# A change to a kernel

A Trainium2 kernel in raw Bass. Each change is traced through the code before it is run; then its result is given, and at the end why.

## The inputs

The reference program's inputs, by name, type and shape:

~~~text
x: float32 [4, 256, 256]
ctx_512: float32 [4, 256, 64]
L0_xattn_W0: float32 [8, 64, 32]
L0_xattn_a_self0: float32 [8, 32]
L0_xattn_a_neigh0: float32 [8, 32]
L0_xattn_b0: float32 [8, 32]
L0_xattn_W1: float32 [8, 256, 32]
L0_xattn_a_self1: float32 [8, 32]
L0_xattn_a_neigh1: float32 [8, 32]
L0_xattn_b1: float32 [8, 32]
L0_ffn_gate_w: float32 [16, 256]
L0_ffn_w_gate: float32 [16, 256, 176]
L0_ffn_w_up: float32 [16, 256, 176]
L0_ffn_w_down: float32 [16, 176, 256]
L0_ffn_sw_gate: float32 [256, 352]
L0_ffn_sw_up: float32 [256, 352]
L0_ffn_sw_down: float32 [352, 256]
L1_xattn_Wq: float32 [2048, 256]
L1_xattn_w_kc_q: float32 [16, 128, 192]
L1_xattn_w_kc_kv: float32 [16, 128, 64]
L1_xattn_W_qr: float32 [16, 192, 64]
L1_xattn_W_kr: float32 [16, 64, 64]
L1_xattn_Wo: float32 [256, 2048]
L1_ffn_w13: float32 [1408, 256]
L1_ffn_w2: float32 [256, 704]
L1_ffn_norm_w: float32 [704]
~~~

## The kernel

This version passes the check below. Parts that the changes do not touch are left out, as marked.

~~~python
from contextlib import ExitStack
import numpy as np
import concourse.bass as bass
from concourse import mybir
F32 = mybir.dt.float32
F16 = mybir.dt.float16
BF16 = mybir.dt.bfloat16
U32 = mybir.dt.uint32
ALU = mybir.AluOpType
ACT = mybir.ActivationFunctionType
AX_X = mybir.AxisListType.X
P = 128
# ... lines 13 to 15 left out
TB = S // P
KT = D // P
CD = 64
GH, GO = 8, 32
# ... lines 20 to 29 left out
def build(nc, a, out):
    ctx = ExitStack()
    with ctx:
        def sb(name, shape, dt=F32):
            return ctx.enter_context(nc.sbuf_tensor(name, shape, dt))
        def sem(name):
            return ctx.enter_context(nc.semaphore(name))
# ... lines 37 to 88 left out
        Sm = sb("Sm", [P, 2, TB, GH])
        Ri = sb("Ri", [P, TB, GH])
        rX = at([TB, GH, GO])
# ... lines 92 to 160 left out
        before = place[0]
# ... lines 162 to 197 left out
        q2 = piece([2, HID], BF16)
        yt = piece([2, D])
        weighed = piece([HID])
        is1 = sb("is1", [P, 2])
        is2 = sb("is2", [P, 2])
        fstat = sb("fstat", [P, B, 6])
        fveps = sb("fveps", [P, B, TB])
        fnow = sb("fnow", [P, 6])
        amax1 = sb("amax1", [P, 1])
        amax2 = sb("amax2", [P, 1])
        scl1 = sb("scl1", [P, 1])
        scl2 = sb("scl2", [P, 1])
        ms = sb("ms", [P, 1])
        msq = sb("msq", [P, 1])
        rms = sb("rms", [P, 1])
        unround = sb("unround", [P, 1])
        eout = nc.dram_tensor("eout", (ZROW + 1, D), F32, kind="Internal").ap()
        ld_x = sem("ld_x")
        ld_ctxT = sem("ld_ctxT")
        ld_gat = sem("ld_gat")
        ld_const = sem("ld_const")
        ld_attn = sem("ld_attn")
        ld_ffn0 = sem("ld_ffn0")
        ld_sh = sem("ld_sh")
        ld_w13 = sem("ld_w13")
        ld_kv = sem("ld_kv")
        st_out = [sem(f"st_out{g}") for g in range(2)]
        st_eout = [sem(f"st_eout{g}") for g in range(2)]
        st_z = sem("st_z")
        consts_ready = sem("consts_ready")
        abd_ready = sem("abd_ready")
        wa_mm = sem("wa_mm")
        wa_ready = sem("wa_ready")
        ctxb_ready = sem("ctxb_ready")
        nbrow_mm = sem("nbrow_mm")
        nb_split = sem("nb_split")
# ... lines 234 to 239 stand in the diff
        agg_read = sem("agg_read")
        elu_ready = sem("elu_ready")
        elu_exp = sem("elu_exp")
        h_ready = sem("h_ready")
        veps_ready = sem("veps_ready")
        rstd_ready = sem("rstd_ready")
        u_ready = sem("u_ready")
        leak_done = sem("leak_done")
        e_ready = sem("e_ready")
        exp_done = sem("exp_done")
        et_mm = sem("et_mm")
        et_evac = sem("et_evac")
        agg_mm = sem("agg_mm")
        rows_mm = sem("rows_mm")
        x1_ready = sem("x1_ready")
        xln_ready = sem("xln_ready")
        lnT_mm = sem("lnT_mm")
        lnT_evac = sem("lnT_evac")
        split_ready = sem("split_ready")
        cT_mm = sem("cT_mm")
        cT_evac = sem("cT_evac")
        dT_mm = sem("dT_mm")
        dT_evac = sem("dT_evac")
        nT_mm = sem("nT_mm")
        nT_evac = sem("nT_evac")
        c_mm = sem("c_mm")
        c_evac = sem("c_evac")
        d_mm = sem("d_mm")
        d_evac = sem("d_evac")
        n_mm = sem("n_mm")
        n_evac = sem("n_evac")
        p_mm = sem("p_mm")
        p_evac = sem("p_evac")
        logit_mm = sem("logit_mm")
        route_exp_in = sem("route_exp_in")
        route_exp = sem("route_exp")
# ... lines 276 to 345 left out
        def _(sp):
            sp.sem_inc(st_out[0], 16)
            sp.sem_inc(st_out[1], 16)
            sp.sem_inc(st_eout[0], 16)
            sp.sem_inc(st_eout[1], 16)
# ... lines 351 to 390 left out
            sp.dma_start(nwb[:, :], a["nw"].partition_broadcast(P)).then_inc(ld_w13, 16)
            sp.dma_start(w13f, a["w13T"].rearrange("(k p) n -> p k n", p=P)).then_inc(ld_w13, 16)
            sp.dma_start(w2f[:, 0:5, :], a["w2T"][0:5 * P, :].rearrange("(k p) n -> p k n", p=P),
                         ).then_inc(ld_w13, 16)
            sp.dma_start(w2f[0:HID - 5 * P, 5, :], a["w2T"][5 * P:HID, :]).then_inc(ld_w13, 16)
            sp.wait_ge(disp_mm, 8)
            sp.dma_start(swg[:, :, :], a["swg"].rearrange("(k p) n -> p k n", p=P)).then_inc(ld_sh, 16)
            sp.dma_start(swu[:, :, :], a["swu"].rearrange("(k p) n -> p k n", p=P)).then_inc(ld_sh, 16)
            with sp.Fori(0, E // NW - 1) as i:
                for f in range(NW):
                    sp.wait_ge(exo_ready, i * NW + (f + 1) + 1)
                    sp.dma_start(eout[bass.ds(i * (NW * CAP) + f * CAP, CAP), :], eoS[:, f % 2, :],
                                 ).then_inc(st_eout[f % 2], 16)
                    load_expert(i * NW + (NW + f), f)
            for f in range(NW):
                sp.wait_ge(exo_ready, E - NW + f + 1 + 1)
                sp.dma_start(eout[(E - NW + f) * CAP:(E - NW + f + 1) * CAP, :], eoS[:, f % 2, :],
                             ).then_inc(st_eout[f % 2], 16)
            with sp.Fori(0, B) as b:
                for t in range(TB):
                    sp.wait_ge(f_out, b * TB + (t + 1) + 1)
                    sp.dma_start(out[bass.ds(b * S + t * P, P), :], yt[:, t, :]).then_inc(st_out[t], 16)
            sp.wait_ge(st_out[0], 16 * B + 16)
            sp.wait_ge(st_out[1], 16 * B + 16)
            sp.wait_ge(st_eout[0], 16 * (E // 2) + 16)
            sp.wait_ge(st_eout[1], 16 * (E // 2) + 16)
            sp.wait_ge(st_z, 16)
        @block.tensor
        def _(pe):
            pe.sem_inc(agg_mm, 1)
            pe.sem_inc(et_mm, 1)
            pe.sem_inc(q_mm, 1)
            pe.sem_inc(et2_mm, 1)
            pe.sem_inc(cx_mm, 1)
            pe.sem_inc(exd_mm, 1)
            pe.sem_inc(o_mm, 1)
# ... lines 427 to 432 stand in the diff
                mm = pe.matmul(bank[0][0:CD, 0:16], w0T[:, k, :], abd[:, 0, k, :], start=k == 0, stop=k == 1)
            mm.then_inc(wa_mm, 1)
            for f in range(KT):
                for k in range(KT):
                    mm = pe.matmul(bank[1 + f][:, 0:16], w1T[:, k, f * P:(f + 1) * P], abd[:, 1, k, :],
                                   start=k == 0, stop=k == 1)
            mm.then_inc(wa_mm, 1)
            pe.wait_ge(wa_ready, 13)
            pe.wait_ge(ld_const, 16 * 4)
            def prep(p, k, j):
                l, bb = k // 2, k % 2
                nk = l + 1
                ft = [ctxb[:, bb, :]] if l == 0 else [hT[bb][:, 0, :], hT[bb][:, 1, :]]
                if j == 2:
# ... lines 447 to 456 stand in the diff
                        for i in range(nk):
                            rhs, c = ((was[l][:, i, :], GH), ((w1 if l else w0)[:, i, :], D))[j]
                            mm = pe.matmul(bk[:, t * c:(t + 1) * c], ft[i][:, t * P:(t + 1) * P], rhs,
                                           start=i == 0, stop=i == nk - 1)
                else:
                    for h in (2 * j - 4, 2 * j - 3):
                        mm = pe.matmul(bk[:, (h % 2) * S:(h % 2 + 1) * S], pick[:, h, :], parts[:, :],
                                       start=True, stop=True)
                mm.then_inc(prep_mm, 1)
            def neighbour_rows(p, k):
                l, bb = k // 2, k % 2
                if l == 0:
                    pe.wait_ge(ctxb_ready, p * 2 + (bb + 1))
# ... lines 470 to 476 stand in the diff
                mm.then_inc(nbrow_mm, 1)
            def head_transposes(p, i):
                n = p * 32 + i
                pe.wait_ge(exp_done, p * 64 + (2 * i + 2) + 1)
                pe.wait_ge(et_evac, p * 32 + max(i - 1, 0) + 1)
                for t in range(TB):
                    for m in range(TB):
                        c = m * S + t * P
                        mm = pe.transpose(bank[4 + i % 2][:, c:c + P], Ex[:, i % 2, t, m * P:(m + 1) * P], ident[:, :])
                mm.then_inc(et_mm, 1)
# ... lines 487 to 493 stand in the diff
                for m in range(TB):
                    mm = pe.matmul(bank[6 + k % 2][32 * j:32 * j + 32, (h // 4) * S:(h // 4 + 1) * S],
                                   featS[:, k % 2, m, h * GO:(h + 1) * GO], ETs[:, i % 2, m, :],
# ... lines 497 to 506 stand in the diff
                        mm = pe.transpose(bank[2][:, c:c + P],
                                          rX[:, t, 4 * g:4 * g + 4, :].rearrange("p h o -> p (h o)"), ident[:, :])
                mm.then_inc(sums_mm, 1)
            def to_rows(p, bb):
                pe.wait_ge(h_ready, p * 4 + (bb + 3))
                pe.wait_ge(lnT_evac, p * 2 + bb + 1)
                for t in range(TB):
                    for g in range(KT):
                        c = t * D + g * P
                        mm = pe.transpose(bank[3][:, c:c + P], hT[bb][:, g, t * P:(t + 1) * P], ident[:, :])
                mm.then_inc(rows_mm, 1)
            def ln_transposes(p, bb):
                pe.wait_ge(xln_ready, p * 4 + (2 * bb + 2))
                for k in range(KT):
                    for t in range(TB):
                        c = k * S + t * P
                        mm = pe.transpose(bank[3][:, c:c + P], xln[:, t, k * P:(k + 1) * P], ident[:, :])
                mm.then_inc(lnT_mm, 1)
            with pe.Fori(0, B // 2) as p:
                neighbour_rows(p, 0)
                for j in range(6):
                    prep(p, 0, j)
                for i in range(4 * GH + 1):
                    k, h = i // GH, i % GH
                    if i < 4 * GH:
# ... lines 532 to 538 stand in the diff
                            neighbour_rows(p, k + 1)
                            prep(p, k + 1, 0)
                        if h == 4:
                            prep(p, k + 1, 1)
                        if h == 5:
                            prep(p, k + 1, 2)
                        if h == 6:
                            prep(p, k + 1, 3)
                            prep(p, k + 1, 4)
                        if h == 7:
                            prep(p, k + 1, 5)
                    if k == 3 and h == 4:
                        to_rows(p, 0)
                    if i == 4 * GH:
                        ln_transposes(p, 0)
                to_rows(p, 1)
                ln_transposes(p, 1)
            pe.wait_ge(lnT_evac, B + 1)
            pe.wait_ge(ld_ffn0, 16 * 3)
            for t in range(NT):
                for k in range(KT):
                    mm = pe.matmul(bank[7][:, t * E:(t + 1) * E], xlnT[:, k, t * P:(t + 1) * P], gwT[:, k, :],
                                   start=k == 0, stop=k == 1)
            mm.then_inc(logit_mm, 1)
            pe.wait_ge(ld_attn, 16 * 6)
            for j in range(AJ):
                for h in (2 * j, 2 * j + 1):
                    mm = pe.matmul(bank[j // 2][h % 2 * CD:(h % 2 + 1) * CD, j % 2 * AQ:(j % 2 + 1) * AQ],
                                   krT[:, h, :], qrT[:, h, :], start=True, stop=True, tile_position=(0, h % 2 * CD))
                if j % 2 == 1:
                    mm.then_inc(cT_mm, 1)
            pe.wait_ge(sel_ready, 1)
            mm = pe.matmul(bank[6][:, 0:P], upper[:, :], selb[:, :, :].rearrange("p t e -> p (t e)"),
                           start=True, stop=True)
            for k in range(1, NT):
                mm = pe.matmul(bank[6][:, k * E:P], onesb[:, :], selb[:, 0:NT - k, :].rearrange("p t e -> p (t e)"),
                               start=False, stop=True, skip_group_check=True)
# ... lines 576 to 846 left out
        def _(act):
            act.sem_inc(prep_act, 1)
            act.sem_inc(sums_evac, 1)
            act.sem_inc(elu_exp, 1)
            act.sem_inc(et_evac, 1)
            act.sem_inc(lnT_evac, 1)
            act.sem_inc(exo_ready, 1)
            act.sem_inc(q_evac, 1)
            act.sem_inc(ex2_ready, 1)
            act.sem_inc(et2_act, 1)
            act.sem_inc(exp_done, 1)
            act.sem_inc(f_q2, 1)
            act.sem_inc(f_q2T, 1)
            def prep_copy(p, k, j):
                act.wait_ge(prep_mm, p * 24 + (6 * k + j + 1) + 1)
                if j == 1:
                    act.wait_ge(agg_mm, p * 32 + max(8 * (k - 1), 0) + 1)
                    dst = featS[:, k % 2, :, :].rearrange("p t d -> p (t d)")
                else:
                    act.wait_ge(leak_done, p * 64 + max(16 * (k - 1), 0) + 1)
                    dst = NB[:, k % 2, 2 * j - 4:2 * j - 2, :].rearrange("p h s -> p (h s)")
                act.activation(dst, bank[j % 4][:, :], ACT.Copy).then_inc(prep_act, 1)
            with act.Fori(0, B // 2) as p:
                act.wait_ge(ld_ctxT, 16)
                act.wait_ge(prep_mm, p * 24 + 1)
                for bb in range(2):
                    act.activation(ctxb[:, bb, :], ctxT[:, bass.ds(p * (2 * S) + bb * S, S)],
                                   ACT.Copy).then_inc(ctxb_ready, 1)
                for j in (1, 3):
                    prep_copy(p, 0, j)
                for i in range(4 * GH + 1):
                    k, h = i // GH, i % GH
                    if i < 4 * GH:
                        act.wait_ge(et_mm, p * 32 + max(i - 1, 0) + 1)
                        for t in range(TB):
                            act.wait_ge(e_ready, p * 64 + (2 * i + t + 1))
                            act.activation(Ex[:, i % 2, t, :], L[:, i % 2, t, :], ACT.Exp,
                                           bias=M[:, i % 2, t:t + 1], scale=-1.0,
                                           accum_out=Sm[:, k % 2, t, h:h + 1]).then_inc(exp_done, 1)
                    if i > 0:
                        act.wait_ge(et_mm, p * 32 + i + 1)
# ... lines 888 to 895 stand in the diff
                    if (h == 2 and i > 2) or i == 4 * GH:
# ... lines 897 to 904 stand in the diff
                        act.wait_ge(lnT_mm, p * 2 + 1)
                        act.activation(xlnT[:, :, bass.ds(p * (2 * S), S)],
                                       bank[3][:, :].rearrange("p (k s) -> p k s", k=KT),
                                       ACT.Copy).then_inc(lnT_evac, 1)
                act.wait_ge(lnT_mm, p * 2 + 2)
                act.activation(xlnT[:, :, bass.ds(p * (2 * S) + S, S)],
                               bank[3][:, :].rearrange("p (k s) -> p k s", k=KT), ACT.Copy).then_inc(lnT_evac, 1)
            act.wait_ge(route_exp_in, 1)
            act.activation(prob[:, :, :], prob[:, :, :], ACT.Exp).then_inc(route_exp, 1)
            for q in range(4):
                act.wait_ge(cT_mm, q + 1)
                act.activation(cT[:, 2 * q:2 * q + 2, :].rearrange("p j q -> p (j q)"), bank[q][:, 0:2 * AQ],
                               ACT.Copy).then_inc(cT_evac, 1)
            for q in range(4):
                act.wait_ge(c_mm, q + 1)
                act.activation(cQ[:, 2 * q:2 * q + 2, :, :].rearrange("p j t c -> p (j t c)"),
                               bank[(4, 5, 0, 1)[q]][0:96, :], ACT.Copy).then_inc(c_evac, 1)
            for q in range(2):
                act.wait_ge(dT_mm, q + 1)
                act.activation(dT[:, 4 * q:4 * q + 4, :].rearrange("p j k -> p (j k)"), bank[2 + q][:, :],
                               ACT.Copy).then_inc(dT_evac, 1)
            for q in range(2):
                act.wait_ge(d_mm, q + 1)
                act.activation(dK[:, 4 * q:4 * q + 4, :].rearrange("p j c -> p (j c)"), bank[4 + q][:, :],
                               ACT.Copy).then_inc(d_evac, 1)
            for q in range(4):
                act.wait_ge(nT_mm, q + 1)
                act.activation(nT[:, 2 * q:2 * q + 2, :].rearrange("p j d -> p (j d)"), bank[q][:, :],
                               ACT.Copy).then_inc(nT_evac, 1)
            for q in range(4):
                act.wait_ge(p_mm, q + 1)
                act.activation(Pw[:, 2 * q:2 * q + 2, :].rearrange("p j d -> p (j d)"), bank[4 + q % 2][:, :],
                               ACT.Copy).then_inc(p_evac, 1)
            for q in range(4):
                act.wait_ge(n_mm, q + 1)
                src = bank[q][:, :].rearrange("p (j t c) -> p t j c", j=2, t=2)
# ... lines 941 to 1080 left out
        def _(dve):
            dve.sem_inc(prep_dve, 1)
            dve.sem_inc(agg_read, 1)
            dve.sem_inc(x1_ready, 1)
            dve.sem_inc(x3_ready, 1)
            dve.sem_inc(et2_dve, 1)
            dve.sem_inc(exm_ready, 1)
            dve.sem_inc(cx_evac, 1)
            dve.sem_inc(f_g_ready, 1)
            dve.sem_inc(f_out, 1)
            dve.sem_inc(leak_done, 1)
            dve.sem_inc(ri2_ready, 1)
            steps = [0]
            def link(ins, base=0, alone=False):
                steps[0] += 1
                ins.then_inc(dve_step, 1)
                count = base + steps[0]
                if alone:
                    count = dve.to_reg(count)
                    dve.wait_ge(consts_ready, 1)
                dve.wait_ge(dve_step, count)
# ... lines 1102 to 1113 left out
                for t in range(TB):
                    ins = dve.tensor_scalar(dst[:, t, :], row(b, t), mv[:, t, 0:1], rstd[:, t:t + 1],
                                            ALU.subtract, ALU.mult)
                    if signal is None:
                        link(ins, base)
                    else:
                        ins.then_inc(signal, 1)
            def layernorm(b, base, veps_sem, rstd_sem, count, dst):
                layernorm_stats(b, base, veps_sem)
                layernorm_apply(b, base, rstd_sem, count, dst)
            dve.memset(unround[:, :], -ROUND).then_inc(big_ready, 1)
            dve.memset(half[:, :], -0.5).then_inc(consts_ready, 1)
            dve.memset(zrow[:, :], 0.0).then_inc(zero_ready, 1)
            for w in wan:
                dve.memset(w[:, :, :], 0.0).then_inc(zero_ready, 1)
            dve.memset(onesb[:, :], 1.0).then_inc(big_ready, 1)
            dve.memset(Lp[:, :, E:E + TOPK], BIG).then_inc(big_ready, 1)
            dve.wait_ge(ld_gat, 16 * 7)
            for l in range(2):
                for i in range(2):
                    dve.tensor_tensor(abd[:, l, :, i * GH:(i + 1) * GH], blockmask[:, :, :],
                                      acol[:, l, i, :].unsqueeze(2).to_broadcast([P, KT, GH]),
                                      ALU.mult).then_inc(abd_ready, 1)
            dve.wait_ge(ld_const, 16 * 4)
            dve.tensor_copy(identh[:, :], ident[:, :]).then_inc(big_ready, 1)
            dve.tensor_copy(upper[:, :], upperf[:, :]).then_inc(big_ready, 1)
            dve.tensor_copy(iotah[:, :], iotaf[:, :]).then_inc(big_ready, 1)
            dve.tensor_copy(pick[:, :, :], pickf[:, :].unsqueeze(2).to_broadcast([NR, GH, P])).then_inc(wa_ready, 1)
            dve.wait_ge(zero_ready, 3)
            dve.wait_ge(wa_mm, 1)
            dve.tensor_copy(was[0][:, 0, :], bank[0][0:CD, 0:GH]).then_inc(wa_ready, 1)
            for r in ROWS:
                dve.tensor_copy(wan[0][:, 0, r:r + GH], bank[0][0:CD, GH:2 * GH]).then_inc(wa_ready, 1)
            dve.wait_ge(wa_mm, 2)
            for f in range(KT):
                dve.tensor_copy(was[1][:, f, :], bank[1 + f][:, 0:GH]).then_inc(wa_ready, 1)
# ... lines 1150 to 1156 stand in the diff
                    selfp = bank[0][:, 0:TB * GH].rearrange("p (t h) -> p t h", t=TB)
                    link(dve.tensor_copy(selfS[:, k % 2, :, :], selfp), p * GAT_STEPS)
                    dve.tensor_scalar(self02[:, k % 2, :, :], selfp, 0.2, None, ALU.mult).then_inc(prep_dve, 1)
                else:
                    dve.tensor_copy(NB[:, k % 2, 2 * j - 4:2 * j - 2, :].rearrange("p h s -> p (h s)"),
                                    bank[j % 4][:, :]).then_inc(prep_dve, 1)
            def split_rows(p, k):
                dve.wait_ge(nbrow_mm, p * 4 + (k + 1))
                dve.wait_ge(prep_mm, p * 24 + 6 * k + 1)
                link(dve.tensor_copy(parts[:, :], bank[2][0:NR, 0:S]), p * GAT_STEPS)
                link(dve.tensor_tensor(rest[64:NR, :], bank[2][64:NR, 0:S], parts[64:NR, :], ALU.subtract),
                     p * GAT_STEPS)
                link(dve.tensor_copy(parts[64:NR, :], rest[64:NR, :]), p * GAT_STEPS)
                link(dve.tensor_tensor(rest[96:NR, :], rest[96:NR, :], parts[96:NR, :], ALU.subtract), p * GAT_STEPS)
                dve.tensor_copy(parts[96:NR, :], rest[96:NR, :]).then_inc(nb_split, 1)
            def elu_first(p, k):
                base = p * GAT_STEPS
                l = k // 2
                dve.wait_ge(sums_evac, p * 4 + (k + 1) + 1)
                dve.wait_ge(agg_mm, p * 32 + (8 * k + 8) + 1)
                dve.wait_ge(elu_exp, p * 4 + k + 1)
                dve.tensor_tensor(y0[:, :, :].rearrange("p g s -> p (g s)"), bank[6 + k % 2][:, :],
                                  rT[:, :, :].rearrange("p g s -> p (g s)"), ALU.mult).then_inc(agg_read, 1)
                dve.wait_ge(agg_read, p * 4 + (k + 1) + 1)
                for g in range(KT):
                    link(dve.tensor_scalar(r0[:, g, :], y0[:, g, :], bcol[:, l, g:g + 1], 0.0, ALU.add, ALU.max), base)
                link(dve.tensor_scalar(y0[:, 0, :], y0[:, 0, :], bcol[:, l, 0:1], 0.0, ALU.add, ALU.min), base)
                dve.tensor_scalar(y0[:, 1, :], y0[:, 1, :], bcol[:, l, 1:2], 0.0, ALU.add,
                                  ALU.min).then_inc(elu_ready, 1)
            def elu_last(p, k):
                dve.wait_ge(elu_exp, p * 4 + (k + 1) + 1)
                dve.scalar_tensor_tensor(hT[k % 2][:, :, :], y0[:, :, :], -1.0, r0[:, :, :], ALU.add,
                                         ALU.add).then_inc(h_ready, 1)
            def add_rows(p, bb):
                dve.wait_ge(rows_mm, p * 2 + (bb + 1))
                xb = X[:, bass.ds(p * (2 * TB) + bb * TB, TB), :].rearrange("p t d -> p (t d)")
                dve.tensor_tensor(xb, xb, bank[3][:, :], ALU.add).then_inc(x1_ready, 1)
                held = dve.to_reg(p * 2 + (bb + 1) + 1)
                dve.wait_ge(consts_ready, 1)
                dve.wait_ge(x1_ready, held)
            def keep_rows(p, bb):
                t0 = p * (2 * TB) + bb * TB
                xh = xhi[:, bass.ds(t0, TB), :]
                dve.wait_ge(xln_ready, p * 4 + (2 * bb + 2))
                link(dve.tensor_copy(xh, xln[:, :, :]), p * GAT_STEPS)
                link(dve.tensor_tensor(xlo[:, bass.ds(t0, TB), :], xln[:, :, :], xh, ALU.subtract), p * GAT_STEPS)
            def adjacency(p, bb):
                layernorm_apply(p * 2 + bb, p * GAT_STEPS, rstd_ready, p * 4 + (bb + 1), maskN[:, bb, :, :])
                link(dve.tensor_scalar(maskN[:, bb, :, :], maskN[:, bb, :, :], 1.0, -MASK, ALU.subtract,
                                       ALU.mult), p * GAT_STEPS)
            with dve.Fori(0, B // 2) as p:
                base = p * GAT_STEPS
                steps[0] = 0
                layernorm_stats(p * 2, base, veps_ready)
                split_rows(p, 0)
                prep_copy(p, 0, 0)
                prep_copy(p, 0, 2)
                adjacency(p, 0)
# ... lines 1215 to 1224 stand in the diff
                            dve.scalar_tensor_tensor(L[:, i % 2, t, :], NB[:, k % 2, h, :],
                                                     selfS[:, k % 2, t, h:h + 1], U[:, i % 4, t, :],
                                                     ALU.add, ALU.min).then_inc(leak_done, 1)
                        for t in range(TB):
                            held = dve.to_reg(p * 64 + (2 * i + t + 1) + 1)
                            dve.wait_ge(consts_ready, 1)
                            dve.wait_ge(leak_done, held)
                            dve.tensor_tensor_reduce(L[:, i % 2, t, :], L[:, i % 2, t, :], maskN[:, k % 2, t, :],
                                                     1.0, 3.4e38, ALU.add, ALU.min, M[:, i % 2, t:t + 1],
# ... lines 1234 to 1250 stand in the diff
                        prep_copy(p, k + 1, 2 * h - 10)
                    if i == 2:
                        layernorm_stats(p * 2 + 1, base, veps_ready)
                    if i == 4:
                        adjacency(p, 1)
                    if k == 3 and h == 6:
                        add_rows(p, 0)
                        layernorm_stats(p * 2, base, veps_ready)
                    if k == 3 and h == 7:
                        layernorm_apply(p * 2, base, rstd_ready, p * 4 + 3, xln, xln_ready)
                        keep_rows(p, 0)
                add_rows(p, 1)
                layernorm_stats(p * 2 + 1, base, veps_ready)
                dve.wait_ge(lnT_mm, p * 2 + 1)
                layernorm_apply(p * 2 + 1, base, rstd_ready, p * 4 + 4, xln, xln_ready)
                keep_rows(p, 1)
                assert steps[0] == GAT_STEPS, steps[0]
            dve.wait_ge(lnT_mm, B)
            base = (B // 2) * GAT_STEPS
            steps[0] = 0
            dve.wait_ge(big_ready, 6)
            dve.wait_ge(logit_mm, 1)
            link(dve.tensor_copy(Lp[:, :, 0:E], bank[7][:, 0:NT * E].rearrange("p (t e) -> p t e", t=NT)), base)
            for t in range(NT):
                link(dve.max(top8[:, t, :], Lp[:, t, :]), base)
            dve.tensor_tensor(prob[:, :, :], Lp[:, :, 0:E], top8[:, :, 4:5].to_broadcast([P, NT, E]),
                              ALU.subtract).then_inc(route_exp_in, 1)
            for t in range(NT):
                link(dve.match_replace(rep[:, t, :], top8[:, t, :], Lp[:, t, :], -BIG), base)
            link(dve.tensor_scalar(sel[:, :, :], rep[:, :, 0:E], -BIG, None, ALU.is_equal), base)
            dve.tensor_copy(selb[:, :, :], sel[:, :, :]).then_inc(sel_ready, 1)
            dve.wait_ge(route_exp, 1)
            link(dve.tensor_reduce(ssum[:, :], prob[:, :, :], AX_X, ALU.add), base)
            link(dve.reciprocal(srec[:, :], ssum[:, :]), base)
            link(dve.tensor_tensor(prob[:, :, :], prob[:, :, :], srec[:, :].unsqueeze(2).to_broadcast([P, NT, E]),
                                   ALU.mult), base)
# ... lines 1287 to 1289 left out
            link(dve.reciprocal(srec[:, :], ssum[:, :]), base)
            link(dve.tensor_tensor(wgt[:, :, :], wgt[:, :, :], srec[:, :].unsqueeze(2).to_broadcast([P, NT, E]),
# ... lines 1292 to 1297 left out
            for g in range(4):
                for t in range(NT):
                    dve.tensor_tensor(disp[:, t, 4 * g:4 * g + 4, :],
                                      iotah[:, :].unsqueeze(1).to_broadcast([P, 4, CAP]),
                                      slotv[:, t, 4 * g:4 * g + 4].unsqueeze(2).to_broadcast([P, 4, CAP]),
                                      ALU.is_equal).then_inc(disp_ready, 1)
            link(dve.tensor_tensor(key[:, :, :], rowof[:, :].unsqueeze(1).to_broadcast([P, NT, E]), rank,
# ... lines 1305 to 1310 left out
            link(dve.tensor_tensor(eq[:, :, :, :], key[:, :, :].unsqueeze(2).to_broadcast([P, NT, TOPK, E]),
                                   keytop[:, :, 0:TOPK].unsqueeze(3).to_broadcast([P, NT, TOPK, E]),
                                   ALU.is_equal), base)
            link(dve.tensor_tensor(eq[:, :, :, :], eq[:, :, :, :],
                                   wgt[:, :, :].unsqueeze(2).to_broadcast([P, NT, TOPK, E]), ALU.mult), base)
# ... lines 1316 to 1389 left out
            def att_inverse(b, j, first=False):
# ... lines 1391 to 1393 left out
                dve.reciprocal(R2[:, j % 2, :, :], S2[:, j % 2, :, :]).then_inc(ri2_ready, 1)
# ... lines 1395 to 1401 left out
            def ff_first(b, t, base):
# ... lines 1403 to 1409 left out
                link(dve.reciprocal(scl1[:, :], is1[:, t:t + 1]), base)
# ... lines 1411 to 1429 left out
            def ff_second(n, g, base):
# ... lines 1431 to 1433 left out
                link(dve.reciprocal(scl2[:, :], is2[:, g:g + 1]), base)
# ... lines 1435 to 1493 left out
            ff_largest(0, base)
            ff_second(0, 0, base)
            att_add(B - 1)
            ff_gate(1, 1, base)
            ff_first(1, 1, base)
            ff_first_integers(3, 1, base)
            ff_mean(1)
            ff_largest(1, base)
            ff_second(1, 1, base)
            dve.wait_ge(x3_ready, B + 1)
            layernorm_stats(B - 1, base, f_veps, keep_at=B - 1)
            base += steps[0]
            FF_STEPS = 27
            with dve.Fori(1, B - 1) as b:
                base3 = b * FF_STEPS + (base - FF_STEPS)
                steps[0] = 0
                for t in range(TB):
                    n = b * TB + t
                    ff_gate(n, t, base3)
                    ff_result(b * TB + (t - 2), b - 1, t)
                    ff_first(b + 1, t, base3)
                    ff_first_integers(b * TB + (t + 2), t, base3)
                    ff_mean(n)
                    ff_largest(n, base3)
                    ff_second(n, t, base3)
                assert steps[0] == FF_STEPS, steps[0]
            base += (B - 2) * FF_STEPS
            steps[0] = 0
            for n in range(NT - 2, NT):
                ff_gate(n, n % 2, base)
                ff_result(n - 2, n // 2 - 1, n % 2)
                ff_mean(n)
                ff_largest(n, base)
                ff_second(n, n % 2, base)
            for n in range(NT - 2, NT):
                ff_result(n, n // 2, n % 2)
# ... lines 1530 to 1535 stand in the diff
                k4 = kv[:, b * TB:(b + 1) * TB, :]
                d4 = kvr[:, b * TB:(b + 1) * TB, 0, :]
                t4 = kvt[:, b * TB:(b + 1) * TB, :]
                H2 = CD // 2
                pool.tensor_tensor(d4, k4, cosd[:, :, :], ALU.mult).then_inc(pool_step, 1)
                pool.tensor_tensor(t4[:, :, 0:H2], k4[:, :, H2:CD], sind[:, :, 0:H2], ALU.mult,
                                   ).then_inc(pool_step, 1)
                pool.tensor_tensor(t4[:, :, H2:CD], k4[:, :, 0:H2], sind[:, :, H2:CD], ALU.mult,
                                   ).then_inc(pool_step, 1)
                pool.wait_ge(pool_step, 5 * b + 3)
                pool.tensor_tensor(d4[:, :, 0:H2], d4[:, :, 0:H2], t4[:, :, 0:H2], ALU.subtract,
                                   ).then_inc(pool_step, 1)
                pool.tensor_tensor(d4[:, :, H2:CD], d4[:, :, H2:CD], t4[:, :, H2:CD], ALU.add,
                                   ).then_inc(pool_step, 1)
            pool.wait_ge(pool_step, 5 * B)
            pool.tensor_copy(kvr[:, :, 1, :], kvr[:, :, 0, :]).then_inc(kvr_ready, 1)
            pool.wait_ge(consts_ready, 1)
            def root(count, veps_sem, rstd_sem, src=None, dst=None):
                pool.wait_ge(veps_sem, count)
# ... lines 1555 to 1573 stand in the diff
                    for t in range(TB):
# ... lines 1575 to 1580 stand in the diff
            for part in range(3):
                y = w13p[:, part, :, :]
                pool.wait_ge(pool_step, 5 * B + part)
                pool.tensor_copy(y, w13f).then_inc(w13_part, 1)
                pool.wait_ge(w13_part, part + 1)
                if part < 2:
                    pool.tensor_tensor(w13f, w13f, y, ALU.subtract).then_inc(pool_step, 1)
            pool.wait_ge(idx_ready, 1)
            pool.wait_ge(st_eout[0], 16 * (E // 2) + 16)
            pool.wait_ge(st_eout[1], 16 * (E // 2) + 16)
            pool.wait_ge(st_z, 16)
            for t in range(NT):
                if t == 6:
                    root(1, l2_veps, l2_rstd)
                for k in range(TOPK):
                    pool.indirect_dma_start(out=gath[:, t * TOPK + k, :], out_offset=None, in_=eout[:, :],
                                            in_offset=bass.IndirectOffsetOnAxis(ap=idx[:, t, k:k + 1], axis=0),
                                            ).then_inc(g_ld[t], 16)
            def normalise(b, j):
                held = pool.to_reg(b * 8 + (j + 1) + 1)
                pool.wait_ge(consts_ready, 1)
                pool.wait_ge(ri2_ready, held)
                for t in range(TB):
                    for h in range(2):
                        pool.tensor_scalar(E2[:, j % 2, t, h, :], E2[:, j % 2, t, h, :],
                                           R2[:, j % 2, t, h:h + 1], 1.0, ALU.mult,
                                           ALU.mult).then_inc(en2_ready, 1)
            normalise(0, 0)
            normalise(0, 1)
            with pool.Fori(0, B - 1) as b:
                root(b + 2, l2_veps, l2_rstd)
                for j in range(2, AH // 2):
                    normalise(b, j)
                for j in range(2):
                    normalise(b + 1, j)
            def ff_root(b):
                root(b + 1, f_veps, f_rstd, fveps[:, b, :], fstat[:, b, 4:6])
            def ff_weigh(n, first=False):
                held = pool.to_reg(n + 1 + 1)
                pool.wait_ge(consts_ready, 1)
                pool.wait_ge(f_g_ready, held)
                if not first:
                    held = pool.to_reg(n)
                    pool.wait_ge(consts_ready, 1)
                    pool.wait_ge(f_t2, held)
# ... lines 1626 to 1639 left out
def _layouts(inp):
# ... lines 1641 to 1646 left out
    for h in range(GH):
        block[h * GO:(h + 1) * GO, h] = -1.0
# ... lines 1649 to 1692 left out
~~~

## The check

Each version is built for the chip and then run in the instruction-level simulator with its race detector on. The run must end, and the outputs must be finite and agree with the reference within bounds. A version can fail by a data race, a semaphore race, a deadlock, NaN or inf, wrong values, a read of memory that it has not written, or a refusal by the build. The simulator fills memory that was never written with NaN and refuses most reads of bytes that still belong to an earlier tile.

## Change 1, to the kernel above

~~~diff
--- before.py
+++ after.py
@@ -234,6 +234,7 @@
         prep_mm = sem("prep_mm")
         prep_act = sem("prep_act")
         prep_dve = sem("prep_dve")
+        inverse_ready = sem("inverse_ready")
         sums_ready = sem("sums_ready")
         sums_mm = sem("sums_mm")
         sums_evac = sem("sums_evac")
@@ -427,6 +428,7 @@
             pe.sem_inc(f_q2T_mm, 1)
             pe.sem_inc(f_o_mm, 1)
             pe.sem_inc(prep_mm, 1)
+            pe.sem_inc(sums_mm, 1)
             pe.wait_ge(ld_gat, 16 * 7)
             pe.wait_ge(abd_ready, 4)
             for k in range(KT):
@@ -447,10 +449,12 @@
                     pe.wait_ge(nb_split, p * 4 + (k + 1))
                 elif j == 3:
                     pe.wait_ge(lnT_evac, p * 2 + 1)
-                elif j % 2 == 0:
-                    pe.wait_ge(prep_dve, p * 12 + (k * 3 + j // 4) + 1)
+                elif j < 2:
+                    pe.wait_ge(prep_act, p * 16 + 4 * k + 1)
+                elif j == 4:
+                    pe.wait_ge(prep_dve, p * 8 + (2 * k + 1) + 1)
                 else:
-                    pe.wait_ge(prep_act, p * 12 + (k * 3 + j // 4) + 1)
+                    pe.wait_ge(prep_act, p * 16 + (4 * k + 1) + 1)
                 bk = bank[j % 4]
                 if j < 2:
                     for t in range(TB):
@@ -470,7 +474,7 @@
                 else:
                     pe.wait_ge(h_ready, p * 4 + (k - 1))
                 pe.wait_ge(sums_evac, p * 4 + max(k - 1, 0) + 1)
-                pe.wait_ge(prep_dve, p * 12 + 3 * k + 1)
+                pe.wait_ge(prep_dve, p * 8 + 2 * k + 1)
                 ft = [ctxb[:, bb, :]] if l == 0 else [hT[bb][:, 0, :], hT[bb][:, 1, :]]
                 for i in range(l + 1):
                     mm = pe.matmul(bank[2][0:NR, 0:S], wan[l][:, i, :], ft[i], start=i == 0, stop=i == l)
@@ -487,7 +491,7 @@
             def head_sum(p, i):
                 k, h = i // GH, i % GH
                 if h == 0:
-                    pe.wait_ge(prep_act, p * 12 + (3 * k + 1) + 1)
+                    pe.wait_ge(prep_act, p * 16 + (4 * k + 1) + 1)
                     pe.wait_ge(agg_read, p * 4 + max(k - 1, 0) + 1)
                 pe.wait_ge(et_evac, p * 32 + (i + 1) + 1)
                 j = h % 4
@@ -497,10 +501,10 @@
                                    start=m == 0, stop=m == 1, tile_position=(0, 32 * j))
                 mm.then_inc(agg_mm, 1)
             def spread_sums(p, k):
-                pe.wait_ge(sums_ready, p * 4 + (k + 1))
+                pe.wait_ge(sums_ready, p * 4 + (k + 1) + 1)
                 pe.wait_ge(sums_evac, p * 4 + k + 1)
                 if k < 3:
-                    pe.wait_ge(prep_dve, p * 12 + (3 * k + 5) + 1)
+                    pe.wait_ge(prep_dve, p * 8 + (2 * k + 4) + 1)
                 for g in range(KT):
                     for t in range(TB):
                         c = g * S + t * P
@@ -532,7 +536,7 @@
                         head_transposes(p, i)
                     if i > 0:
                         head_sum(p, i - 1)
-                        if h == 0:
+                        if (h == 1 and i > 1) or i == 4 * GH:
                             spread_sums(p, k - 1)
                     if k < 3 and h >= 3:
                         if h == 3:
@@ -888,8 +892,10 @@
                         act.wait_ge(agg_mm, p * 32 + max(i - 2, 0) + 1)
                         act.activation(ETs[:, (i - 1) % 2, :, :].rearrange("p t s -> p (t s)"),
                                        bank[4 + (i - 1) % 2][:, :], ACT.Copy).then_inc(et_evac, 1)
-                    if h == 0 and i > 0:
-                        act.wait_ge(sums_mm, p * 4 + k)
+                    if k < 4 and h < 2:
+                        prep_copy(p, k, 4 + h)
+                    if (h == 1 and i > 1) or i == 4 * GH:
+                        act.wait_ge(sums_mm, p * 4 + k + 1)
                         act.wait_ge(agg_read, p * 4 + (k - 1) + 1)
                         act.activation(rT[:, :, :].rearrange("p g s -> p (g s)"), bank[2][:, :],
                                        ACT.Copy).then_inc(sums_evac, 1)
@@ -897,8 +903,6 @@
                         n = k - 1
                         act.wait_ge(elu_ready, p * 4 + (n + 1))
                         act.activation(y0[:, :, :], y0[:, :, :], ACT.Exp).then_inc(elu_exp, 1)
-                    if k < 4 and h == 1:
-                        prep_copy(p, k, 5)
                     if k < 3 and h in (5, 7):
                         prep_copy(p, k + 1, h - 4)
                     if i == 4 * GH:
@@ -1150,7 +1154,7 @@
                 for r in ROWS:
                     dve.tensor_copy(wan[1][:, f, r:r + GH], bank[1 + f][:, GH:2 * GH]).then_inc(wa_ready, 1)
             dve.wait_ge(ld_x, 16)
-            GAT_STEPS = 62
+            GAT_STEPS = 58
             def prep_copy(p, k, j):
                 dve.wait_ge(prep_mm, p * 24 + (6 * k + j + 1) + 1)
                 if j == 0:
@@ -1215,10 +1219,10 @@
                 for i in range(4 * GH + 1):
                     k, h = i // GH, i % GH
                     if i < 4 * GH:
-                        if h in (0, 4):
-                            dve.wait_ge(prep_dve, p * 12 + (3 * k + 2 + h // 4) + 1)
-                        if h in (2, 6):
-                            dve.wait_ge(prep_act, p * 12 + (3 * k + 2 + h // 4) + 1)
+                        if h == 0:
+                            dve.wait_ge(prep_dve, p * 8 + (2 * k + 2) + 1)
+                        elif h % 2 == 0:
+                            dve.wait_ge(prep_act, p * 16 + (4 * k + 1 + h // 2) + 1)
                         dve.wait_ge(u_ready, p * 64 + (2 * i + 2) + 1)
                         dve.wait_ge(exp_done, p * 64 + max(2 * i - 2, 0) + 1)
                         for t in range(TB):
@@ -1234,17 +1238,12 @@
                                                      ).then_inc(e_ready, 1)
                     if h == 0 and i > 0:
                         dve.wait_ge(exp_done, p * 64 + 2 * i + 1)
-                        link(dve.reciprocal(Ri[:, :, :], Sm[:, (k - 1) % 2, :, :]), base)
-                        if k > 1:
-                            dve.wait_ge(sums_mm, p * 4 + k - 1)
-                        dve.tensor_copy(rX[:, :, :, :], Ri[:, :, :].unsqueeze(3).to_broadcast([P, TB, GH, GO]),
-                                        ).then_inc(sums_ready, 1)
+                        dve.wait_ge(sums_ready, p * 4 + (k - 1) + 1)
+                        dve.reciprocal(Ri[:, :, :], Sm[:, (k - 1) % 2, :, :]).then_inc(inverse_ready, 1)
                     if (h == 2 and i > 2) or i == 4 * GH:
                         elu_first(p, k - 1)
                     if (h == 3 and i > 3) or i == 4 * GH:
                         elu_last(p, k - 1)
-                    if k < 4 and h == 0:
-                        prep_copy(p, k, 4)
                     if k < 3 and h == 5:
                         split_rows(p, k + 1)
                     if k < 3 and h in (5, 6):
@@ -1530,6 +1529,7 @@
         @block.gpsimd
         def _(pool):
             pool.sem_inc(u_ready, 1)
+            pool.sem_inc(sums_ready, 1)
             pool.sem_inc(en2_ready, 1)
             pool.wait_ge(ld_kv, 16 * 3)
             for b in range(B):
@@ -1555,19 +1555,29 @@
                 src = veps[:, :] if src is None else src
                 dst = rstd[:, :] if dst is None else dst
                 pool.tensor_tensor(dst, src, half[:, 0:src.shape[1]], ALU.pow).then_inc(rstd_sem, 1)
+            def spread_inverses(p, k):
+                held = pool.to_reg(p * 4 + (k + 1))
+                pool.wait_ge(consts_ready, 1)
+                pool.wait_ge(inverse_ready, held)
+                pool.wait_ge(sums_mm, held)
+                pool.tensor_copy(rX[:, :, :, :], Ri[:, :, :].unsqueeze(3).to_broadcast([P, TB, GH, GO]),
+                                 ).then_inc(sums_ready, 1)
             with pool.Fori(0, B // 2) as p:
                 root(p * 4 + 1, veps_ready, rstd_ready)
                 for i in range(4 * GH):
                     k, h = i // GH, i % GH
                     if i == 4:
                         root(p * 4 + 2, veps_ready, rstd_ready)
-                    if h % 2 == 0:
-                        held = pool.to_reg(p * 12 + (3 * k + 2 + h // 4) + 1)
+                    if h == 0:
+                        held = pool.to_reg(p * 8 + (2 * k + 2) + 1)
                         pool.wait_ge(consts_ready, 1)
-                    if h in (0, 4):
                         pool.wait_ge(prep_dve, held)
-                    if h in (2, 6):
+                    elif h % 2 == 0:
+                        held = pool.to_reg(p * 16 + (4 * k + 1 + h // 2) + 1)
+                        pool.wait_ge(consts_ready, 1)
                         pool.wait_ge(prep_act, held)
+                    if k > 0 and h == 3:
+                        spread_inverses(p, k - 1)
                     held = pool.to_reg(p * 64 + 2 * max(i - 3, 0) + 1)
                     pool.wait_ge(consts_ready, 1)
                     pool.wait_ge(leak_done, held)
@@ -1575,6 +1585,7 @@
                         pool.tensor_scalar(U[:, i % 4, t, :], NB[:, k % 2, h, :], 0.2, self02[:, k % 2, t, h:h + 1],
                                            ALU.mult, ALU.add).then_inc(u_ready, 1)
                 root(p * 4 + 3, veps_ready, rstd_ready)
+                spread_inverses(p, 3)
                 root(p * 4 + 4, veps_ready, rstd_ready)
             pool.wait_ge(ld_w13, 16 * 4)
             pool.wait_ge(disp_mm, 8)
~~~

### Trace

1. Hunks in order.
 - `inverse_ready` is a new semaphore, and `sums_mm` is seeded with 1 on PE.
 - PE `prep` waits are renumbered for banks 0 and 1; `neighbour_rows`, `head_sum` and `spread_sums` get new counts on `prep_dve`, `prep_act` and `sums_ready`.
 - PE `spread_sums` moves from h==0 to h==1, or i==32.
 - ACT takes `prep_copy` j=4 (bank 0, NB) at h==0, keeps j=5 at h==1, and evacuates bank 2 into `rT` at h==1 or i==32.
 - DVE: `GAT_STEPS` 62 to 58, new prep waits, reciprocal into `Ri` signals `inverse_ready`; the `rX` copy and j=4 copy are removed.
 - Pool: `sums_ready` is seeded with 1, new `spread_inverses` writes `rX`, new prep waits.

2. Counts of prep copies. DVE does j=0 and j=2 per k: 2 per k, 8 per p. ACT does j=1, 3, 4, 5: 4 per k, 16 per p. Both start at 1. After ACT's copies for k the value is 16p+4k+2, +3, +4, +5. The consumer wait `p * 16 + (4 * k + 1 + h // 2) + 1` gives +3 at h=2 (j=3, heads 2,3), +4 at h=4 (j=4), +5 at h=6 (j=5). At h=0 `prep_dve` 8p+2k+3 means j=2, heads 0,1. DVE and Pool use the same counts. Every NB head is covered.

3. Do banks 0 and 1 get overwritten while read? `j < 2` waits `prep_act` 16p+4k+1: all four ACT copies of k-1. That covers bank 0's j=4 reader, bank 1's j=5 reader and bank 3's j=3 reader. The DVE read of bank 0 for j=0 is covered before j=4 by `prep_dve` 8p+2k+2. j=5 waits 16p+4k+2, which is j=1 copied. At k=0, p=0 the values 1, 2, 2 come from the seed, DVE j=0 and ACT j=1. `head_sum` waits 16p+4k+2, the featS copy. All banks are held apart.

4. Can ACT's new NB write hit a live reader? For k=2 `leak_done` >= 64p+17 means heads 0 to 7 have been through DVE. Pool's U reads of those heads precede DVE's through `u_ready`. For k=0 in the next p the value 64p+1 covers everything earlier. The write is ordered.

5. Bank 2. Spread(0) at PE i=9 waits `prep_dve` 8p+5, which is j=2 of k=1 copied (2·1+2+1). `neighbour_rows` for k=2 at i=11 waits `sums_evac` 4p+2, the evacuation of spread(0), and `prep_dve` 8p+5. For p=1, k=0 it waits `sums_evac` 5, all four evacuated, and `prep_dve` 9. `rT` is rewritten only after `agg_read` 4p+k, the previous `elu_first`. No overlap appears.

6. Semaphore values for the inverse chain, p=0. DVE i=8: `sums_ready` >= 1 (seed), reciprocal, `inverse_ready`=1. Pool i=11: held=1, `inverse_ready` >= 1, `sums_mm` >= 1 (seed), copy, `sums_ready`=2. PE i=9 spread waits 2, then `sums_mm`=2. ACT i=9 waits `p * 4 + k + 1` = 2. Middle, k=2: DVE i=16 waits `sums_ready` 2, so `Ri` has been read; Pool i=19 waits both semaphores at 2, so the transposes of `rX` are complete. Last, i=32: DVE waits 4, Pool waits 4 and 4, PE waits 5, ACT waits `sums_mm` 5. In p=1 everything shifts by 4. The counts agree.

7. Does PE at i=9 waiting on Pool at i=11 close a cycle? Pool must finish U(8), U(9) and U(10). U(10) needs `leak_done` 15, DVE head 6, and `prep_act` 7, which ACT's j=3 for k=1 gives at i=7. `inverse_ready` needs DVE i=8, which needs `exp_done` 17 (ACT exp of head 7) and U(8). None needs PE's work after its i=9 stop. ACT at i=9 has evacuated head 8 before blocking on `sums_mm`, so PE's `head_sum(8)` with `et_evac` 10 passes. DVE i=10 needs `exp_done` 19, given before that block, then holds in `elu_first` for `sums_evac`. PE i=11 holds on `h_ready` for DVE i=11, whose `elu_exp` comes from ACT i=10. The chain runs forward.

8. End of p. Pool runs U(31), then `root(p * 4 + 3)`, whose stats come from DVE i=30; those need `rows_mm` from PE i=28, which needs `h_ready` of k=2 from DVE i=27. That in turn needs spread(2), done by Pool before U(27). DVE i=31 needs U(31) and this root, then DVE i=32 gives the reciprocal that Pool's `spread_inverses(p, 3)` awaits. Only afterwards does `root(p * 4 + 4)` wait on final stats, which come after `elu_last(3)`. No cycle.

9. ACT j=4 at i=8 waits `prep_mm` 24p+12, the PE prep at i=6, which waits on DVE j=0 at i=5. At i=0 ACT does its exponentials first; these need heads 0 and 1 only, from DVE j=2. No cycle here either.

10. The reciprocal lost its `link` wait. Is `Sm` overwritten early? The next writer of slot 0 is the exponential of head 16. Pool waits `inverse_ready` at i=11 before U(11), DVE waits that through `u_ready`, and ACT waits DVE through `e_ready`. For slot 1 at i=32, Pool's wait precedes the next p's U. Completion is carried by semaphore rather than by issue order; the Trainium skill's "VectorE: DVE Perf Modes" warns that its drain does not protect visibility, but here no DVE op reads `Ri`.

11. `GAT_STEPS`: the removed link ran at i=8, 16, 24, 32, four times, and the other removed calls had no link. 62-4=58, so the assertion holds and `p * GAT_STEPS` bases remain exact.

12. Pool legality: `Ri` and `rX` are SBUF, with a three-dimension broadcast read behind the partitions. The skill's GPSIMD page bars PSUM, and names cross-core reads as a hazard; this copy stays within each partition, with a producer on DVE waited on. One more semaphore is added; the total is partly unprinted. The region under `rX` from `at` is unprinted too, but its first write is later than before and its last reader is still PE's spread(3), after the write.

13. After the loop, bank 0's last ACT read precedes the `lnT_evac` B+1 signal that PE awaits, so later matmuls there are ordered. The riskiest new access is Pool's write of `rX` against PE's transposes, closed by `pool.wait_ge(sums_mm, held)` and, for the read, by `sums_ready` 4p+k+2. The forecast is that the run ends with correct values.

Verdict before the run: it passes the check (chance of passing: 88 in 100).

### Result

The version passed the check.

## Why change 1 passed

A near version deadlocked:

~~~text
DeadlockException: Deadlock detected!
simulate(): machine quiescent with 7 timeline(s) still parked — deadlock:
  Core 0: PL waits for DVE, DVE waits for PL.
  The program has branches, so an instruction said to be still to come may never run.
  Core 0: PL is stuck at I-6108 (EventSemaphore, just before kernel.py:1563): inverse_ready (Sem124) is 3 and must be >= 4. DVE I-3991 (Reciprocal, kernel.py:1242) adds 1 on each pass of its loop, and DVE is stuck in that loop at I-4524; 3 more instructions would add to it.
[cut]
~~~

From that version to this one:

~~~diff
--- before.py
+++ after.py
@@ -1585,6 +1585,6 @@
                         pool.tensor_scalar(U[:, i % 4, t, :], NB[:, k % 2, h, :], 0.2, self02[:, k % 2, t, h:h + 1],
                                            ALU.mult, ALU.add).then_inc(u_ready, 1)
+                root(p * 4 + 3, veps_ready, rstd_ready)
                 spread_inverses(p, 3)
-                root(p * 4 + 3, veps_ready, rstd_ready)
                 root(p * 4 + 4, veps_ready, rstd_ready)
             pool.wait_ge(ld_w13, 16 * 4)
~~~

The easiest place to break is the end of Pool's loop body. DVE computes row statistics at i=30 (`if k == 3 and h == 6`). At i=31 its `layernorm_apply(p * 2, base, rstd_ready, p * 4 + 3, ...)` needs Pool's third root. Only at i=32 does DVE issue the reciprocal that raises `inverse_ready` to 4p+4. The passing code runs `root(p * 4 + 3, ...)` before `spread_inverses(p, 3)`, so Pool serves DVE first and then waits for it.

The near version swaps these two lines. Its message shows Pool stuck with `inverse_ready` at 3 and needing 4. Three reciprocals (i=8, 16, 24) have run in the first pass, and the fourth, at i=32, is still to come. The message names I-3991 and counts 3 more instructions that add to `inverse_ready`, which makes the four reciprocals of one loop body; it does not say which of them is the missing one. DVE is stuck inside that loop at I-4524, likely on the root that Pool has not issued; the excerpt does not print that wait.

The deciding rule comes from the code: each queue takes its waits in order, so Pool must give the root before blocking on a later DVE result.

The other orders hold by count. `pool.wait_ge(sums_mm, held)` keeps the copy off `rX` until the preceding transposes finish, and `sums_ready`, seeded with 1, keeps DVE off `Ri` until Pool has read it. `GAT_STEPS` falls by the four removed links, from 62 to 58.

The trace in hindsight. The forecast was right. Step 8 decided it: it places the third root before `spread_inverses(p, 3)` and shows that DVE i=31 needs that root before its i=32 reciprocal. The near run confirms this dependence, with `inverse_ready` at 3 against 4. Step 12 rested partly on left-out lines, the storage under `rX` from `at` and the semaphore total; the pass settles both for the build and the simulator. A chip run was not run.

To carry over. When work moves from one engine's queue to another's, place each new wait against the results the receiving engine still owes the engine it waits for, especially at the end of the loop body, where the last trip's order differs from the middle ones.
